# A change to a kernel

A Trainium2 kernel in raw Bass. Each change is traced through the code before it is run; then its result is given, and at the end why.

## The inputs

From the reference program:

~~~python
kernel_name = 'mk_xattn_seq_d2_seqx_r8_94ce6d'
~~~

The reference program's inputs, by name, type and shape:

~~~text
x: float32 [4, 256, 256]
ctx_2048: float32 [4, 256, 256]
mask_BxS2_bf1: bool [4, 256]
L0_xattn_Wq: float32 [256, 256]
L0_xattn_Wk: float32 [256, 256]
L0_xattn_Wv: float32 [256, 256]
L0_xattn_Wo: float32 [256, 256]
L0_xattn_ln_gamma: float32 [256]
L0_xattn_ln_beta: float32 [256]
L0_xattn_gate: float32 [1]
L1_xattn_ln1_scale: float32 [256]
L1_xattn_ln1_offset: float32 [256]
L1_xattn_wq1: float32 [256, 2048]
L1_xattn_bq1: float32 [2048]
L1_xattn_wk1: float32 [256, 2048]
L1_xattn_bk1: float32 [2048]
L1_xattn_wv1: float32 [256, 2048]
L1_xattn_bv1: float32 [2048]
L1_xattn_wo1: float32 [2048, 256]
L1_xattn_bo1: float32 [256]
L1_xattn_bias_k1: float32 [1, 1, 16, 128]
L1_xattn_bias_v1: float32 [1, 1, 16, 128]
L1_xattn_ln2_scale: float32 [256]
L1_xattn_ln2_offset: float32 [256]
L1_xattn_wq2: float32 [256, 2048]
L1_xattn_bq2: float32 [2048]
L1_xattn_wk2: float32 [256, 2048]
L1_xattn_bk2: float32 [2048]
L1_xattn_wv2: float32 [256, 2048]
L1_xattn_bv2: float32 [2048]
L1_xattn_wo2: float32 [2048, 256]
L1_xattn_bo2: float32 [256]
L1_xattn_bias_k2: float32 [1, 1, 16, 128]
L1_xattn_bias_v2: float32 [1, 1, 16, 128]
L1_xattn_ln_mlp_scale: float32 [256]
L1_xattn_ln_mlp_offset: float32 [256]
L1_xattn_w_fc1: float32 [256, 1024]
L1_xattn_b_fc1: float32 [1024]
L1_xattn_w_fc2: float32 [1024, 256]
L1_xattn_b_fc2: float32 [256]
~~~

## The kernel

This version passes the check below. Parts that the changes do not touch are left out, as marked.

~~~python
from contextlib import ExitStack
import numpy as np
import concourse.bass as bass
from concourse import mybir
from concourse.alu_op_type import AluOpType as ALU
ACT = mybir.ActivationFunctionType
F32 = mybir.dt.float32
F32R = mybir.dt.float32r
U8 = mybir.dt.uint8
AX_X = mybir.AxisListType.X
P = 128
BATCH, SEQ, HID = 4, 256, 256
KT = HID // P
ROWS = BATCH * SEQ
RT = ROWS // P
HEADS = 16
EPS = 1e-5
HD0 = HID // HEADS
HG0 = 4
NG0 = HEADS // HG0
SCALE0 = float(HD0) ** -0.5
LAYERS = 2
HD = 128
GH = 2
GROUPS = HEADS // GH
GW = GH * HD
SCALE = float(HD) ** -0.5
TOK = SEQ + 1
KW = SEQ + 2
BWR = HEADS + 2
STEPS = 16
# ... lines 32 to 38 left out
C_V, C_Q, C_K, C_SMALL, C_O, C_BV, C_END = 0, 512, 1024, 1536, 1542, 2054, 2054 + 2 * GH * BWR
C_LN, C_GATE, C_B1, C_MASK, C_COLS = 0, 16, 17, 25, 29
C0_Q, C0_K, C0_V, C0_O, C0_END = 0, 1024, 2048, 2560, 3584
def first_body(j):
    return isinstance(j, int) and j == 0
def build_program(nc, x_rows, x_t, ctx_rows, ctx_t, mask_rows, cols, ident_in, w0, wg, bo18, w2, b2, out):
    with ExitStack() as ctx:
        def sb(name, shape, dt=F32, on=ctx):
            return on.enter_context(nc.sbuf_tensor(name, shape, dt))
        def sem(name):
            return ctx.enter_context(nc.semaphore(name))
        bank = [ctx.enter_context(nc.psum_tensor(f"bank{i}", [P, 512], F32)) for i in range(8)]
        prm = sb("prm", [P, C_COLS])
        ident = sb("ident", [P, P])
        x = sb("x", [P, RT, HID])
        ctxH, ctxL = sb("ctxH", [P, KT, ROWS], F32R), sb("ctxL", [P, KT, ROWS], F32R)
        hH, hL = sb("hH", [P, KT, ROWS], F32R), sb("hL", [P, KT, ROWS], F32R)
        ln_st = sb("ln_st", [P, RT, 6])
        ln_mv = sb("ln_mv", [P, RT, 2])
        ln_sd = sb("ln_sd", [P, RT])
        ln_rs = sb("ln_rs", [P, RT])
# ... lines 60 to 65 stand in the diff
        sm = sb("sm", [P, 4, 2])
        rs = sb("rs", [P, 4, 2])
        l0 = ctx.enter_context(ExitStack())
        w0H, w0L = sb("w0H", [P, C0_END], F32R, l0), sb("w0L", [P, C0_END], F32R, l0)
        q0 = sb("q0", [P, NG0, ROWS], F32, l0)
        k0H, k0L = sb("k0H", [P, NG0, ROWS], F32R, l0), sb("k0L", [P, NG0, ROWS], F32R, l0)
        v0 = sb("v0", [P, RT, HID], F32, l0)
        mask8 = sb("mask8", [P, ROWS], U8, l0)
        maskb = sb("maskb", [P, ROWS], F32, l0)
        maskc = sb("maskc", [P, SEQ], F32, l0)
# ... lines 76 to 101 stand in the diff
        aH, aL = sb("aH", [P, 2, GH, 512], F32R, l1), sb("aL", [P, 2, GH, 512], F32R, l1)
        pr = sb("pr", [P, 2, 2, TOK], F32, l1)
        ptH, ptL = sb("ptH", [P, 2, 512], F32R, l1), sb("ptL", [P, 2, 512], F32R, l1)
        pb = sb("pb", [P, RT, BWR], F32, l1)
        pbT = sb("pbT", [BWR, ROWS], F32, l1)
        bo = sb("bo", [BWR, LAYERS, HID], F32, l1)
        bw = sb("bw", [BWR, HID], F32, l1)
# ... lines 109 to 112 left out
        d_prm, d_ident, d_crows, d_w0, d_xt, d_ct, d_x, d_mask = [
            sem(n) for n in ("d_prm", "d_ident", "d_crows", "d_w0", "d_xt", "d_ct", "d_x", "d_mask")]
        d_wa, d_wo, d_bo, d_w2, d_b2, d_out, d_w0q = [
            sem(n) for n in ("d_wa", "d_wo", "d_bo", "d_w2", "d_b2", "d_out", "d_w0q")]
        ln_stat, ln_agg, ln_sqrt, ln_rcp, ln_xn, ln_tr, ln_y_done, ln_hi, ln_lo = [
            sem(n) for n in ("ln_stat", "ln_agg", "ln_sqrt", "ln_rcp", "ln_xn", "ln_tr", "ln_y_done", "ln_hi", "ln_lo")]
        sp_hi, sp_lo, c_hi, c_lo = sem("sp_hi"), sem("sp_lo"), sem("c_hi"), sem("c_lo")
        mask_s, mask_ready, v0p_zero = sem("mask_s"), sem("mask_ready"), sem("v0p_zero")
        v0_cp = sem("v0_cp")
        gate_t = sem("gate_t")
        pj_mm, pj_hi, pj_lo = sem("pj_mm"), sem("pj_hi"), sem("pj_lo")
        vp_hi, vp_lo, mk_cp = sem("vp_hi"), sem("vp_lo"), sem("mk_cp")
        g_qm, g_s, g_max, g_exp, g_rs, g_norm = [
            sem(n) for n in ("g_qm", "g_s", "g_max", "g_exp", "g_rs", "g_norm")]
        g_t, g_pth, g_ptl, g_pv, g_ah, g_al, g_wo, g_add = [
            sem(n) for n in ("g_t", "g_pth", "g_ptl", "g_pv", "g_ah", "g_al", "g_wo", "g_add")]
        w_hi_b = sem("w_hi_b")
        w_hi, w_v, w_q, w_k, w_o, bv_d = sem("w_hi"), sem("w_v"), sem("w_q"), sem("w_k"), sem("w_o"), sem("bv_d")
        kb_cp, pb_ones = sem("kb_cp"), sem("pb_ones")
# ... lines 132 to 138 left out
        m_whi, m_w, m_xb, f1_mm, f1_gelu, f1_hi, f1_lo, f2_mm, f2_add = [
            sem(n) for n in ("m_whi", "m_w", "m_xb", "f1_mm", "f1_gelu", "f1_hi", "f1_lo", "f2_mm", "f2_add")]
        as_f32 = lambda ap: ap.bitcast(F32)
        def three_passes(pe, dst, lhs, rhs, first, last):
# ... lines 143 to 162 stand in the diff
            if last and k >= 14:
                return {14: (8, 9), 15: (10, 11), 17: (12, 13), 18: (14, 15)}.get(k, ())
            return () if first and k < WO_LAG else (k - WO_LAG,)
        def value_bank(j, m):
            return bank[2] if first_body(j) and m in (1, 3) else bank[6]
        def output_bank(m, last):
            return bank[4] if last and m >= 8 and m % 2 == 1 else bank[7]
# ... lines 170 to 183 stand in the diff
            sp.wait_ge(g_add, 2 * BATCH)
            sp.dma_start(bo[:, :, :], bo18).then_inc(d_bo, 16)
            sp.dma_start(w2raw[:, :], w2).then_inc(d_w2, 16)
            sp.dma_start(b2b[:, :], b2).then_inc(d_b2, 16)
            with sp.Fori(1, LAYERS * GROUPS + 1) as n:
                sp.wait_ge(w_k, n)
                sp.dma_start(stage[:, 0:C_O], wg[n, :, 0:C_O]).then_inc(d_wa, 16)
                sp.wait_ge(w_o, n)
                sp.dma_start(stage[:, C_O:C_END], wg[n, :, C_O:C_END]).then_inc(d_wo, 16)
            for r in range(RT):
                sp.wait_ge(f2_add, r + 1)
                sp.dma_start(out[r * P:(r + 1) * P, :], res[:, r, :]).then_inc(d_out, 16)
            sp.wait_ge(d_out, 16 * RT)
        @block.tensor
        def _(pe):
            def ln_transposes(n, half):
                pe.wait_ge(ln_xn, n * RT + 4 * half + 4)
                for kt in range(KT):
                    for i in range(4):
                        mm = pe.transpose(bank[2 * half + kt][:, i * P:(i + 1) * P], xn[:, 4 * half + i, kt * P:(kt + 1) * P],
# ... lines 204 to 238 stand in the diff
                    c = C0_V + kt * HID
                    r = slice(i * P, i * P + P)
                    mm = three_passes(pe, dst[:, 0:HID], (anH[:, kt, r], anL[:, kt, r]),
                                      (w0H[:, c:c + HID], w0L[:, c:c + HID]), kt == 0, kt == KT - 1)
                mm.then_inc(pj_mm, 1)
            pe.wait_ge(c_lo, 5)
            pe.wait_ge(pj_lo, 16)
            pe.wait_ge(v0_cp, 8)
            def gated_batch(b, first=False, last=False):
                for k in range(HEADS + (TAIL0 if last else 0)):
                    if k < HEADS:
# ... lines 250 to 252 left out
                        for qt in range(2):
                            lhs = q0m[:, k % 4, qt * P:(qt + 1) * P]
                            dst = bank[k % 2][:, qt * SEQ:(qt + 1) * SEQ]
                            pe.matmul(dst, lhs, k0H[:, k // HG0, bass.ds(b * SEQ, SEQ)], start=True, stop=False)
                            mm = pe.matmul(dst, lhs, k0L[:, k // HG0, bass.ds(b * SEQ, SEQ)], start=False, stop=True)
                        mm.then_inc(g_s, 1)
                    c = k + HEADS - WO_LAG0 if k < HEADS else k - WO_LAG0
                    if 0 <= c < 4 and (k >= HEADS or not first):
# ... lines 261 to 263 left out
                        for g in range(2 * half, 2 * half + 2):
                            q = slice(qt * P, (qt + 1) * P)
                            w = C0_O + g * HID
                            mm = three_passes(pe, bank[6 + qt][:, 0:HID], (a0H[:, g, q], a0L[:, g, q]),
                                              (w0H[:, w:w + HID], w0L[:, w:w + HID]), g == 0, g == NG0 - 1)
                        if half == 1:
                            mm.then_inc(g_wo, 1)
                    m = k - PV_LAG0
                    if (m >= 0 or not first) and m < HEADS:
                        n, head = b * HEADS + m, m % HEADS
                        g = head // HG0
                        if head % HG0 == 0:
                            pe.wait_ge(vp_lo, b * NG0 + m // HG0 + 1)
                            if not (first and m < 2 * HG0):
                                pe.wait_ge(g_al, b * NG0 + m // HG0 - 1)
# ... lines 279 to 285 stand in the diff
                        mm.then_inc(g_pv, 1)
                    m = k - T_LAG0
                    if (m >= 0 or not first) and m < HEADS:
                        n = b * HEADS + m
# ... lines 290 to 292 left out
                        for tt in range(2):
                            for qt in range(2):
                                mm = pe.transpose(bank[2 + m % 2][:, tt * SEQ + qt * P:tt * SEQ + (qt + 1) * P],
                                                  p0[:, m % 4, qt, tt * P:(tt + 1) * P], ident[:, :])
                        mm.then_inc(g_t, 1)
            gated_batch(0, first=True)
            with pe.Fori(1, BATCH - 1) as b:
                gated_batch(b)
            gated_batch(BATCH - 1, last=True)
# ... lines 302 to 308 stand in the diff
                    pe.wait_ge(w_v, L * GROUPS + j * 2 + m // 8 + 1)
                if not (first_body(j) and m < 2):
                    before = 1 if first_body(j) and m < 5 else 0
                    pe.wait_ge(v_lo, L * 64 + j * STEPS + m - before)
                r = slice((bp * 4 + m % 4) * P, (bp * 4 + m % 4 + 1) * P)
                for kt in range(KT):
                    mm = three_passes(pe, value_bank(j, m)[:, 0:GW], (ctxH[:, kt, r], ctxL[:, kt, r]),
                                      weights("v", slot, kt * GW, GW), kt == 0, kt == KT - 1)
                mm.then_inc(v_mm, 1)
            def project_qk(L, j, u, is_q):
                slot, bp, h = (u // 4) % 2, (u // 2) % 2, u % 2
                ready, free, done, to = (w_q, q_lo, q_mm, 4) if is_q else (w_k, k_lo, k_mm, 5)
                if is_q and u == 2 and first_body(j):
                    pe.wait_ge(ln_lo, (L + 1) * 4 + 4)
# ... lines 323 to 326 left out
                inH, inL = (hH, hL) if is_q else (ctxH, ctxL)
                r = slice(bp * 512, bp * 512 + 512)
                for kt in range(KT):
                    if is_q and u == 0 and first_body(j):
                        pe.wait_ge(ln_lo, (L + 1) * 4 + kt + 1)
                    mm = three_passes(pe, bank[to][:, :], weights("q" if is_q else "k", slot, kt * GW + h * HD, HD),
# ... lines 333 to 434 left out
            pe.wait_ge(c_lo, 9)
            with pe.Fori(0, LAYERS) as L:
# ... lines 437 to 443 left out
                body(L, 0, first=True)
                with pe.Fori(1, BODIES - 1) as j:
                    body(L, j)
                body(L, BODIES - 1, last=True)
# ... lines 448 to 454 stand in the diff
                    pe.wait_ge(f1_gelu, i - 1)
                for kt in range(KT):
                    if f == 0:
# ... lines 458 to 464 stand in the diff
            for r in range(RT):
                pe.wait_ge(f1_lo, (r // 4 + 1) * FT)
                if r >= 2:
                    pe.wait_ge(f2_add, r - 1)
                for f in range(FT):
                    q = slice(r * P, (r + 1) * P)
                    c = slice(f * HID, (f + 1) * HID)
                    mm = three_passes(pe, bank[6 + r % 2][:, 0:HID], (gH[:, f, q], gL[:, f, q]),
                                      (w2H[:, c], w2L[:, c]), f == 0, f == FT - 1)
                mm.then_inc(f2_mm, 1)
        @block.scalar
        def _(act):
            def load_table(func):
                act.activation(unread[:, :], prm[:, C_MASK:C_MASK + 1], func)
            def ln_sqrts(n, half):
                act.wait_ge(ln_agg, n * 4 + 2 * half + 2)
                h = slice(4 * half, 4 * half + 4)
                act.activation(ln_sd[:, h], ln_sd[:, h], ACT.Sqrt).then_inc(ln_sqrt, 1)
            def ln_his(n, half, kts=range(KT)):
                for kt in kts:
                    u = 2 * half + kt
                    act.wait_ge(ln_tr, n * 4 + u + 1)
                    if not (first_body(n) and half == 0):
                        act.wait_ge(ln_lo, n * 4 + u - 1)
                    act.nop(nofuse=True)
                    c = C_LN + n * 4 + kt
                    act.activation(ln_y[:, kt, :], bank[2 * half + kt][:, :], ACT.Identity, bias=prm[:, bass.ds(c + 2, 1)],
                                   scale=prm[:, bass.ds(c, 1)]).then_inc(ln_y_done, 1)
                    act.wait_ge(ln_y_done, n * 4 + u + 1)
                    dst = (anH if first_body(n) else hH)[:, kt, half * 512:half * 512 + 512]
                    act.activation(dst, ln_y[:, kt, :], ACT.Copy).then_inc(ln_hi, 1)
            def split_his(parts):
# ... lines 497 to 524 stand in the diff
                    if (m >= 0 or not first) and m < HEADS:
                        n = b * HEADS + m
                        act.wait_ge(g_t, n + 1)
                        if not (first and m < 2):
                            act.wait_ge(g_pv, n - 1)
                        act.activation(pt0H[:, m % 2, :], bank[2 + m % 2][:, :], ACT.Copy).then_inc(g_pth, 1)
                    if k < HEADS:
                        n = b * HEADS + k
                        act.wait_ge(g_max, n + 1)
                        if not (first and k < 4):
                            act.wait_ge(g_t, n - 3)
                        for qt in range(2):
                            e = act.activation(p0[:, k % 4, qt, :], s0[:, k % 2, qt, :], ACT.Exp,
                                               bias=nb[:, k % 4, qt:qt + 1], scale=-1.0,
                                               accum_out=sm[:, k % 4, qt:qt + 1])
                        e.then_inc(g_exp, 1)
                    m = k - PV_LAG0
                    if (m >= 0 or not first) and m < HEADS and m % HG0 == HG0 - 1:
                        g = m // HG0
                        act.wait_ge(g_pv, b * HEADS + m + 1)
                        act.activation(a0H[:, g % NG0, :], bank[4 + g % 2][:, 0:SEQ], ACT.Copy).then_inc(g_ah, 1)
                    if k % HG0 == 0 and k < HEADS and not (last and k == 12):
                        g = k // HG0 + 1
                        if not (first and g < NG0):
                            act.wait_ge(g_pv, b * HEADS + 4 * (g - NG0) + 4)
                        spread_v_hi(b + g // NG0, g % NG0)
# ... lines 551 to 556 left out
            def body(L, j, first=False, last=False):
                for k in range(STEPS + (TAIL if last else 0)):
                    if k < STEPS:
# ... lines 560 to 562 left out
                            act.wait_ge(s_pb, L * 64 + j * STEPS + k - 1)
                        for qt in range(2):
                            e = act.activation(pr[:, k % 2, qt, :], bank[qt][:, 0:TOK], ACT.Exp,
# ... lines 566 to 575 stand in the diff
                        act.activation(pbT[:, i * 512:(i + 1) * 512], bank[6][0:BWR, :], ACT.Copy).then_inc(pbt_cp, 1)
                    if (k >= 2 or not first) and k - 2 < STEPS:
                        m = k - 2
                        _, _, h, b = step(m)
                        act.wait_ge(pv_mm, L * 64 + j * STEPS + m + 1)
                        act.activation(aH[:, (m // 4) % 2, h, b * SEQ:(b + 1) * SEQ], bank[3][:, 0:SEQ],
                                       ACT.Copy).then_inc(a_hi, 1)
                    if (k >= 1 or not first) and k - 1 < STEPS:
                        m = k - 1
                        act.wait_ge(t_mm, L * 64 + j * STEPS + m + 1)
                        act.activation(ptH[:, m % 2, :], bank[2][:, :], ACT.Copy).then_inc(pt_hi, 1)
# ... lines 587 to 595 left out
            def project_qk_hi(L, j, u, is_q):
                g, h = (u // 4) % 2, u % 2
                if is_q:
                    act.wait_ge(q_mm, L * 32 + j * 8 + u + 1)
                    act.activation(qH[:, u % 2, :], bank[4][:, :], ACT.Identity,
                                   bias=small[:, g, h:h + 1]).then_inc(q_hi, 1)
                else:
                    act.wait_ge(k_mm, L * 32 + j * 8 + u + 1)
                    act.activation(kH[:, u % 2, :, 0:SEQ], bank[5][:, :].rearrange("p (b t) -> p b t", b=2),
                                   ACT.Identity, bias=small[:, g, 2 + h:3 + h]).then_inc(k_hi, 1)
            with act.Fori(0, LAYERS) as L:
# ... lines 607 to 610 left out
                project_qk_hi(L, 0, 0, False)
                project_v_hi(L, 0, 2)
                project_v_hi(L, 0, 3)
                load_table(ACT.Exp)
                project_qk_hi(L, 0, 0, True)
                body(L, 0, first=True)
# ... lines 617 to 626 stand in the diff
                if i >= 2:
                    act.wait_ge(f1_lo, i - 1)
                act.activation(gel[:, i % 2, :], bank[4 + i % 2][:, :], ACT.Gelu,
                               bias=prm[:, C_B1 + f:C_B1 + f + 1]).then_inc(f1_gelu, 1)
        @block.vector
        def _(dve):
            def ln_stats(n, r, src):
                dve.bn_stats(ln_st[:, r, :], src).then_inc(ln_stat, 1)
            def ln_vars(n, half):
                h = slice(4 * half, 4 * half + 4)
                dve.wait_ge(ln_stat, n * RT + 4 * half + 4)
# ... lines 638 to 643 left out
            def ln_norms(n, half, src):
# ... lines 645 to 648 left out
                for r in range(4 * half, 4 * half + 4):
                    dve.tensor_scalar(xn[:, r, :], src[:, r, :], ln_mv[:, r, 0:1], ln_rs[:, r:r + 1],
                                      ALU.subtract, ALU.mult).then_inc(ln_xn, 1)
            def ln_los(n, half, kts=range(KT)):
                H, Lo = (anH, anL) if first_body(n) else (hH, hL)
                for kt in kts:
                    dve.wait_ge(ln_hi, n * 4 + 2 * half + kt + 1)
                    r = slice(half * 512, half * 512 + 512)
                    dve.tensor_tensor(Lo[:, kt, r], ln_y[:, kt, :], as_f32(H[:, kt, r]),
                                      ALU.subtract).then_inc(ln_lo, 1)
            def split_los(parts, n0):
                for n, (what, c) in enumerate(parts):
# ... lines 661 to 666 stand in the diff
                for r in range(4 * half, 4 * half + 4):
                    ln_stats(0, r, c_rows[:, r, :])
# ... lines 669 to 702 stand in the diff
                dve.tensor_copy(maskc[:, :], maskb[:, bass.ds(b * SEQ, SEQ)]).then_inc(mk_cp, 1)
                dve.wait_ge(mk_cp, b + 1)
                for k in range(HEADS + (TAIL0 if last else 0)):
# ... lines 706 to 781 left out
            def body(L, j, first=False, last=False):
                for k in range(STEPS + (TAIL + 1 if last else 0)):
                    if k < STEPS:
# ... lines 785 to 789 left out
                        dve.tensor_scalar(nb[:, k % 2, :], mx[:, k % 2, :], -SCALE, None,
                                          ALU.mult).then_inc(s_nb, 1)
# ... lines 792 to 794 left out
                        add_output(L, j, m, last)
                    if last and k == 18:
                        ln_norms(L + 2, 0, x)
# ... lines 798 to 811 stand in the diff
                        dve.wait_ge(a_hi, L * 64 + j * STEPS + m + 1)
                        t = slice(b * SEQ, (b + 1) * SEQ)
                        dve.tensor_tensor(aL[:, (m // 4) % 2, h, t], bank[3][:, 0:SEQ],
                                          as_f32(aH[:, (m // 4) % 2, h, t]), ALU.subtract).then_inc(a_lo, 1)
                    if (k >= 1 or not first) and k - 1 < STEPS:
                        m = k - 1
                        dve.wait_ge(pt_hi, L * 64 + j * STEPS + m + 1)
                        dve.tensor_tensor(ptL[:, m % 2, :], bank[2][:, :], as_f32(ptH[:, m % 2, :]),
                                          ALU.subtract).then_inc(pt_lo, 1)
# ... lines 821 to 823 left out
            with dve.Fori(0, LAYERS) as L:
# ... lines 825 to 831 left out
                project_qk_lo(L, 0, 0, True)
                body(L, 0, first=True)
                with dve.Fori(1, BODIES - 1) as j:
# ... lines 835 to 848 stand in the diff
                dve.tensor_copy(gH[:, f, r], gel[:, i % 2, :]).then_inc(f1_hi, 1)
                dve.wait_ge(f1_hi, i + 1)
                dve.tensor_tensor(gL[:, f, r], gel[:, i % 2, :], as_f32(gH[:, f, r]), ALU.subtract).then_inc(f1_lo, 1)
            dve.wait_ge(m_xb, RT)
            for r in range(RT):
                dve.wait_ge(f2_mm, r + 1)
                dve.tensor_tensor(res[:, r, :], bank[6 + r % 2][:, 0:HID], x[:, r, :], ALU.add).then_inc(f2_add, 1)
        @block.gpsimd
        def _(pool):
            def split(src, hi, lo, count, hi_sem, lo_sem):
                pool.tensor_scalar(hi, src, 1.0, 1.0, ALU.mult, ALU.mult).then_inc(hi_sem, 1)
                pool.wait_ge(hi_sem, count)
                pool.nop(nofuse=True)
                return pool.tensor_tensor(lo, src, as_f32(hi), ALU.subtract).then_inc(lo_sem, 1)
            pool.wait_ge(d_w0, 16)
            pool.nop(nofuse=True)
            for i in range(5):
                c = slice(C0_K + i * 512, C0_K + (i + 1) * 512)
                split(w0raw[:, c], w0H[:, c], w0L[:, c], i + 1, c_hi, c_lo)
            pool.wait_ge(d_ct, 16)
            pool.nop(nofuse=True)
            for i in range(4):
# ... lines 871 to 883 stand in the diff
                                   ALU.mult).then_inc(g_qm, 1)
            def gated_batch(b, first=False, last=False):
                for k in range(HEADS + (1 if last else 0)):
                    if k < HEADS and not (last and k + 2 >= HEADS):
                        if not (first and k < 2):
                            pool.wait_ge(g_s, b * HEADS + k - 1)
                            pool.nop(nofuse=True)
                        masked_q(b + (k + 2) // HEADS, (k + 2) % HEADS)
                    m = k - 1
                    if m >= 0 or not first:
                        pool.wait_ge(g_rs, b * HEADS + m + 1)
                        pool.nop(nofuse=True)
                        for qt in range(2):
# ... lines 897 to 921 stand in the diff
                pool.tensor_tensor(bv[:, :], stage[:, C_BV:C_BV + GH * BWR], stage[:, C_BV + GH * BWR:C_END],
                                   ALU.subtract).then_inc(bv_d, 1)
# ... lines 924 to 930 stand in the diff
                pool.nop(nofuse=True)
                if not (first_body(j) and u < 2):
                    pool.wait_ge(s_mm, L * 64 + j * STEPS + 2 * (u - 1))
                pool.nop(nofuse=True)
                for dst, src in ((kH, kbH), (kL, kbL)):
                    t = pool.tensor_copy(dst[:, u % 2, :, SEQ:KW], as_r(src, g, h))
# ... lines 937 to 939 left out
            def body(L, j, first=False, last=False):
                for k in range(STEPS):
                    if k % 2 == 0 and not (last and k // 2 + 1 >= STEPS // 2):
                        key_bias(L, j, k // 2 + 1)
                    slot, bp, h, b = step(k)
# ... lines 945 to 953 left out
                    head = j * 4 + slot * 2 + h
                    pool.tensor_copy(pb[:, rt:rt + 2, bass.ds(head, 1)], pr[:, k % 2, :, SEQ:TOK]).then_inc(s_pb, 1)
                    g = k // 8
                    n = L * GROUPS + j * 2 + g + 1
                    if k % 8 == 0:
                        split_v(n, (g + 1) % 2)
                    if k % 8 == 1:
                        split_q(n, (g + 1) % 2)
                    if k % 8 == 2:
# ... lines 963 to 972 stand in the diff
                with pool.Fori(1, BODIES - 1) as j:
                    body(L, j)
                body(L, BODIES - 1, last=True)
            pool.wait_ge(d_w2, 16)
            pool.nop(nofuse=True)
# ... lines 978 to 983 left out
def _layout(i):
    f = {k: np.asarray(v) for k, v in i.items()}
    x_rows = f["x"].reshape(ROWS, HID)
    ctx_rows = f["ctx_2048"].reshape(ROWS, HID)
# ... lines 988 to 1002 left out
    w0 = np.ascontiguousarray(np.concatenate(
        [twice(f["L0_xattn_Wq"]), twice(f["L0_xattn_Wk"]), _by_partition(f["L0_xattn_Wv"].T), wo], axis=1))
# ... lines 1005 to 1052 left out
~~~

## The check

Each version is built for the chip and then run in the instruction-level simulator with its race detector on. The run must end, and the outputs must be finite and agree with the reference within bounds. A version can fail by a data race, a semaphore race, a deadlock, NaN or inf, wrong values, a read of memory that it has not written, or a refusal by the build. The simulator fills memory that was never written with NaN and refuses most reads of bytes that still belong to an earlier tile.

## Change 1, to the kernel above

~~~diff
--- before.py
+++ after.py
@@ -60,6 +60,14 @@
         xn = sb("xn", [P, RT, HID])
         ln_y = sb("ln_y", [P, 2, 512])
         stage = sb("stage", [P, C_END])
+        early = ctx.enter_context(ExitStack())
+        xt_raw, ct_raw = sb("xt_raw", [P, KT * ROWS], F32, early), sb("ct_raw", [P, KT * ROWS], F32, early)
+        early.close()
+        wH, wL = [sb("wH0", [P, 2048], F32R)], [sb("wL0", [P, 2048], F32R)]
+        small = sb("small", [P, 2, 6])
+        kbH, kbL = sb("kbH", [P, 2, GH], F32R), sb("kbL", [P, 2, GH], F32R)
+        bv = sb("bv", [P, GH * BWR])
+        bvH, bvL = sb("bvH", [P, 2, GH * BWR], F32R), sb("bvL", [P, 2, GH * BWR], F32R)
         unread = sb("unread", [P, 1])
         mx = sb("mx", [P, 2, 2])
         nb = sb("nb", [P, 4, 2])
@@ -76,26 +84,21 @@
         raws = l0.enter_context(ExitStack())
         anH, anL = sb("anH", [P, KT, ROWS], F32R, raws), sb("anL", [P, KT, ROWS], F32R, raws)
         w0raw = sb("w0raw", [P, C0_END], F32, raws)
-        xt_raw = sb("xt_raw", [P, KT * ROWS], F32, raws)
-        ct_raw = sb("ct_raw", [P, KT * ROWS], F32, raws)
         c_rows = sb("c_rows", [P, RT, HID], F32, raws)
         raws.close()
-        v0p = sb("v0p", [P, 2, HEADS, P], F32R, l0)
         a0H, a0L = sb("a0H", [P, NG0, SEQ], F32R, l0), sb("a0L", [P, NG0, SEQ], F32R, l0)
         q0m = sb("q0m", [P, 4, SEQ], F32R, l0)
         s0 = sb("s0", [P, 2, 2, SEQ], F32, l0)
         p0 = sb("p0", [P, 4, 2, SEQ], F32, l0)
         pt0H, pt0L = sb("pt0H", [P, 2, 512], F32R, l0), sb("pt0L", [P, 2, 512], F32R, l0)
         l0.close()
+        v0p = [h[:, :, :].rearrange("p k (a c) -> p (k a) c", c=P) for h in (hH, hL)]
         w2raw = sb("w2raw", [P, FT * HID])
         w2H, w2L = sb("w2H", [P, FT * HID], F32R), sb("w2L", [P, FT * HID], F32R)
         b2b = sb("b2b", [P, HID])
-        wH, wL = sb("wH", [P, 2, 2048], F32R), sb("wL", [P, 2, 2048], F32R)
+        wH.append(sb("wH1", [P, 2048], F32R))
+        wL.append(sb("wL1", [P, 2048], F32R))
         l1 = ctx.enter_context(ExitStack())
-        small = sb("small", [P, 2, 6], F32, l1)
-        kbH, kbL = sb("kbH", [P, 2, GH], F32R, l1), sb("kbL", [P, 2, GH], F32R, l1)
-        bv = sb("bv", [P, GH * BWR], F32, l1)
-        bvH, bvL = sb("bvH", [P, 2, GH * BWR], F32R, l1), sb("bvL", [P, 2, GH * BWR], F32R, l1)
         qH, qL = sb("qH", [P, 2, 512], F32R, l1), sb("qL", [P, 2, 512], F32R, l1)
         kH, kL = sb("kH", [P, 2, 2, KW], F32R, l1), sb("kL", [P, 2, 2, KW], F32R, l1)
         vH, vL = sb("vH", [P, 2, 4, GW], F32R, l1), sb("vL", [P, 2, 4, GW], F32R, l1)
@@ -143,20 +146,21 @@
             pe.matmul(dst, lhs[0], rhs[0], start=first, stop=False)
             pe.matmul(dst, lhs[0], rhs[1], start=False, stop=False)
             return pe.matmul(dst, lhs[1], rhs[0], start=False, stop=last)
-        SPLITS = [("xt", c) for c in range(0, 2048, 512)] + [("w0", c) for c in range(C0_Q, C0_K, 512)]
-        N_SPLIT_Q = len(SPLITS)
+        SPLITS = [("xt", 0), ("xt", ROWS), ("w0", C0_Q), ("w0", C0_Q + 512), ("xt", 512), ("xt", ROWS + 512)]
         def split_aps(what, c):
             if what == "xt":
                 kt, r = divmod(c, ROWS)
                 return xt_raw[:, c:c + 512], hH[:, kt, r:r + 512], hL[:, kt, r:r + 512]
             return w0raw[:, c:c + 512], w0H[:, c:c + 512], w0L[:, c:c + 512]
-        def v0_part(b, g):
-            return v0[:, bass.ds(b * 2, 2), g * HG0 * HD0:(g + 1) * HG0 * HD0].rearrange(
-                "p t (j d) -> p t j d", j=HG0)
-        def v0p_part(g, lo):
-            v = v0p[:, :, g * HG0:(g + 1) * HG0, :].rearrange("p t j c -> p t (j c)")
-            c = lo * HD0
-            return bass.AP(tensor=v.tensor, offset=v.offset + c, ap=[list(v.ap[0]), list(v.ap[1]), [P + 2 * HD0, HG0], [1, HD0]])
+        def projected(i):
+            return bank[4 + i % 4 if i < 8 else (4 + i) % 8]
+        def v0_part(b, t, g):
+            return v0[:, bass.ds(b * 2 + t, 1), g * HG0 * HD0:(g + 1) * HG0 * HD0].rearrange(
+                "p t (j d) -> p (t j) d", j=HG0)
+        def v0p_part(t, g, lo):
+            v = v0p[t][:, g * HG0:(g + 1) * HG0, :]
+            return bass.AP(tensor=v.tensor, offset=v.offset + lo * HD0,
+                           ap=[list(v.ap[0]), [P + 2 * HD0, HG0], [1, HD0]])
         def step(k):
             return (k // 8) % 2, (k // 4) % 2, (k // 2) % 2, k % 2
         def outputs_at(k, first, last):
@@ -170,14 +174,14 @@
         block = ctx.enter_context(nc.Block())
         @block.sync
         def _(sp):
-            sp.dma_start(c_rows[:, :, :], ctx_rows.rearrange("(r p) c -> p r c", p=P)).then_inc(d_crows, 16)
+            sp.dma_start(xt_raw[:, :], x_t).then_inc(d_xt, 16)
+            sp.dma_start(w0raw[:, C0_Q:C0_K], w0[:, C0_Q:C0_K]).then_inc(d_w0q, 16)
+            sp.dma_start(mask8[:, :], mask_rows).then_inc(d_mask, 16)
             sp.dma_start(prm[:, :], cols).then_inc(d_prm, 16)
             sp.dma_start(ident[:, :], ident_in).then_inc(d_ident, 16)
-            sp.dma_start(xt_raw[:, :], x_t).then_inc(d_xt, 16)
-            sp.dma_start(w0raw[:, C0_Q:C0_K], w0[:, C0_Q:C0_K]).then_inc(d_w0q, 16)
+            sp.dma_start(c_rows[:, :, :], ctx_rows.rearrange("(r p) c -> p r c", p=P)).then_inc(d_crows, 16)
             sp.dma_start(w0raw[:, C0_K:C0_END], w0[:, C0_K:C0_END]).then_inc(d_w0, 16)
             sp.dma_start(ct_raw[:, :], ctx_t).then_inc(d_ct, 16)
-            sp.dma_start(mask8[:, :], mask_rows).then_inc(d_mask, 16)
             sp.dma_start(x[:, :, :], x_rows.rearrange("(r p) c -> p r c", p=P)).then_inc(d_x, 16)
             sp.dma_start(stage[:, 0:C_O], wg[0, :, 0:C_O]).then_inc(d_wa, 16)
             sp.dma_start(stage[:, C_O:C_END], wg[0, :, C_O:C_END]).then_inc(d_wo, 16)
@@ -204,35 +208,34 @@
                                           ident[:, :])
                     mm.then_inc(ln_tr, 1)
             def proj_bank(i):
-                if i >= 8:
+                if 4 <= i < 12:
+                    pe.wait_ge(pj_lo, i - 3)
+                elif 12 <= i < 16:
+                    pe.wait_ge(ln_y_done, i - 11)
+                elif i >= 16:
                     pe.wait_ge(pj_lo, i - 7)
-                elif i >= 4:
-                    pe.wait_ge(ln_y_done, i - 3)
-                return bank[(4 + i) % 8]
-            pe.wait_ge(d_ident, 16)
-            ln_transposes(0, 0)
-            ln_transposes(0, 1)
-            pe.wait_ge(sp_lo, N_SPLIT_Q)
-            for i in range(8):
-                g, half = divmod(i, 2)
+                return projected(i)
+            def project(i, c0, inH, inL):
+                half, g = divmod(i % 8, NG0)
                 dst = proj_bank(i)
                 for kt in range(KT):
-                    c = C0_Q + kt * 512 + g * P
+                    c = c0 + kt * 512 + g * P
                     r = slice(half * 512, half * 512 + 512)
                     mm = three_passes(pe, dst[:, :], (w0H[:, c:c + P], w0L[:, c:c + P]),
-                                      (hH[:, kt, r], hL[:, kt, r]), kt == 0, kt == KT - 1)
+                                      (inH[:, kt, r], inL[:, kt, r]), kt == 0, kt == KT - 1)
                 mm.then_inc(pj_mm, 1)
+            for half in range(2):
+                pe.wait_ge(sp_lo, 4 + 2 * half)
+                for g in range(NG0):
+                    project(half * NG0 + g, C0_Q, hH, hL)
+                if half == 0:
+                    pe.wait_ge(d_ident, 16)
+                ln_transposes(0, half)
             pe.wait_ge(c_lo, 3)
-            pe.wait_ge(ln_lo, 4)
-            for i in range(8):
-                g, half = divmod(i, 2)
-                dst = proj_bank(8 + i)
-                for kt in range(KT):
-                    c = C0_K + kt * 512 + g * P
-                    r = slice(half * 512, half * 512 + 512)
-                    mm = three_passes(pe, dst[:, :], (w0H[:, c:c + P], w0L[:, c:c + P]),
-                                      (anH[:, kt, r], anL[:, kt, r]), kt == 0, kt == KT - 1)
-                mm.then_inc(pj_mm, 1)
+            for half in range(2):
+                pe.wait_ge(ln_lo, 2 + 2 * half)
+                for g in range(NG0):
+                    project(8 + half * NG0 + g, C0_K, anH, anL)
             for i in range(RT):
                 dst = proj_bank(16 + i)
                 for kt in range(KT):
@@ -279,7 +282,7 @@
                         pe.wait_ge(g_ptl, n + 1)
                         for tt in range(2):
                             for i, src in enumerate((pt0H, pt0L)):
-                                mm = pe.matmul(bank[4 + g % 2][:, 0:SEQ], v0p[:, tt, head, :],
+                                mm = pe.matmul(bank[4 + g % 2][:, 0:SEQ], v0p[tt][:, head, :],
                                                src[:, head % 2, tt * SEQ:(tt + 1) * SEQ],
                                                start=(head % HG0 == 0 and tt == 0 and i == 0),
                                                stop=(head % HG0 == HG0 - 1 and tt == 1 and i == 1))
@@ -302,7 +305,7 @@
             pe.wait_ge(g_add, 2 * BATCH)
             def weights(part, slot, c, n):
                 o = {"v": 0, "q": 512, "k": 1024, "o": 1536}[part] + c
-                return wH[:, slot, o:o + n], wL[:, slot, o:o + n]
+                return wH[slot][:, o:o + n], wL[slot][:, o:o + n]
             def project_v(L, j, m):
                 slot, bp = (m // 8) % 2, (m // 4) % 2
                 if m % 8 == 0:
@@ -448,7 +451,7 @@
             ln_transposes(LAYERS + 1, 0)
             pe.wait_ge(w_o, LAYERS * GROUPS + 1)
             for i in range(2 * FT):
-                if i == 2:
+                if i == 4:
                     ln_transposes(LAYERS + 1, 1)
                 half, f = divmod(i, FT)
                 if i >= 2:
@@ -458,7 +461,7 @@
                         pe.wait_ge(ln_lo, (LAYERS + 1) * 4 + 2 * half + kt + 1)
                     c = slice(kt * FF + f * P, kt * FF + (f + 1) * P)
                     r = slice(half * 512, half * 512 + 512)
-                    mm = three_passes(pe, bank[4 + i % 2][:, :], (wH[:, 0, c], wL[:, 0, c]),
+                    mm = three_passes(pe, bank[4 + i % 2][:, :], (wH[0][:, c], wL[0][:, c]),
                                       (hH[:, kt, r], hL[:, kt, r]), kt == 0, kt == KT - 1)
                 mm.then_inc(f1_mm, 1)
             pe.wait_ge(m_w, 4)
@@ -497,28 +500,34 @@
                 for what, c in parts:
                     src, hi, _ = split_aps(what, c)
                     act.activation(hi, src, ACT.Copy).then_inc(sp_hi, 1)
-            act.wait_ge(d_prm, 16)
-            act.activation(prm[:, C_GATE:C_GATE + 1], prm[:, C_GATE:C_GATE + 1], ACT.Tanh).then_inc(gate_t, 1)
-            ln_sqrts(0, 0)
-            ln_sqrts(0, 1)
+            def project_hi(i):
+                act.wait_ge(pj_mm, i + 1)
+                half, g = divmod(i % 8, NG0)
+                dst = (q0 if i < 8 else k0H)[:, g, half * 512:half * 512 + 512]
+                act.activation(dst.bitcast(F32R), projected(i)[:, :], ACT.Copy).then_inc(pj_hi, 1)
             act.wait_ge(d_xt, 16)
             act.wait_ge(d_w0q, 16)
             split_his(SPLITS)
-            ln_his(0, 0)
-            ln_his(0, 1)
-            for i in range(24):
+            act.wait_ge(d_prm, 16)
+            ln_sqrts(0, 0)
+            ln_sqrts(0, 1)
+            act.activation(prm[:, C_GATE:C_GATE + 1], prm[:, C_GATE:C_GATE + 1], ACT.Tanh).then_inc(gate_t, 1)
+            for half in range(2):
+                for g in range(NG0):
+                    project_hi(half * NG0 + g)
+                ln_his(0, half)
+            for i in range(8, 16):
+                project_hi(i)
+            for i in range(16, 24):
                 act.wait_ge(pj_mm, i + 1)
-                src = bank[(4 + i) % 8]
-                if i < 16:
-                    g, half = divmod(i % 8, 2)
-                    dst = (q0 if i < 8 else k0H)[:, g, half * 512:half * 512 + 512]
-                    act.activation(dst.bitcast(F32R), src[:, :], ACT.Copy).then_inc(pj_hi, 1)
-                else:
-                    act.activation(v0[:, i - 16, :], src[:, 0:HID], ACT.Copy).then_inc(v0_cp, 1)
+                act.activation(v0[:, i - 16, :], projected(i)[:, 0:HID], ACT.Copy).then_inc(v0_cp, 1)
+            load_table(ACT.Exp)
             act.wait_ge(v0p_zero, 1)
             act.wait_ge(v0_cp, 8)
             def spread_v_hi(b, g):
-                act.activation(v0p_part(g, 0), v0_part(b, g), ACT.Copy).then_inc(vp_hi, 1)
+                for t in range(2):
+                    a = act.activation(v0p_part(t, g, 0), v0_part(b, t, g), ACT.Copy)
+                a.then_inc(vp_hi, 1)
             def gated_batch(b, first=False, last=False):
                 for k in range(HEADS + (TAIL0 if last else 0)):
                     m = k - T_LAG0
@@ -566,10 +575,10 @@
                                                bias=nb[:, k % 2, qt:qt + 1], scale=SCALE,
                                                accum_out=sm[:, k % 2, qt:qt + 1])
                         e.then_inc(s_exp, 1)
+                    if k < STEPS and not (last and k // 2 + 1 >= STEPS // 2):
+                        project_qk_hi(L, j, k // 2 + 1, k % 2 == 0)
                     if first and k < KT:
                         ln_his(L + 1, 1, (k,))
-                    if k < STEPS and not (last and k // 2 + 1 >= STEPS // 2):
-                        project_qk_hi(L, j, k // 2 + 1, k % 2 == 0)
                     if last and k in (13, 17):
                         i = (k - 13) // 4
                         act.wait_ge(pbt_mm, L * 2 + i + 1)
@@ -617,10 +626,10 @@
                 with act.Fori(1, BODIES - 1) as j:
                     body(L, j)
                 body(L, BODIES - 1, last=True)
+            ln_his(LAYERS + 1, 0)
             ln_sqrts(LAYERS + 1, 1)
-            ln_his(LAYERS + 1, 0)
             for i in range(2 * FT):
-                if i == 2:
+                if i == 4:
                     ln_his(LAYERS + 1, 1)
                 f = i % FT
                 act.wait_ge(f1_mm, i + 1)
@@ -661,6 +670,23 @@
                     src, hi, lo = split_aps(what, c)
                     dve.wait_ge(sp_hi, n0 + n + 1)
                     dve.tensor_tensor(lo, src, as_f32(hi), ALU.subtract).then_inc(sp_lo, 1)
+            def project_lo(i):
+                half, g = divmod(i % 8, NG0)
+                r = slice(half * 512, half * 512 + 512)
+                dve.wait_ge(pj_hi, i + 1)
+                if i < 8:
+                    dve.tensor_tensor(q0[64:P, g, r], projected(i)[64:P, :], q0[64:P, g, r],
+                                      ALU.subtract).then_inc(pj_lo, 1)
+                else:
+                    dve.tensor_tensor(k0L[:, g, r], projected(i)[:, :], as_f32(k0H[:, g, r]),
+                                      ALU.subtract).then_inc(pj_lo, 1)
+            split_los(SPLITS, 0)
+            dve.wait_ge(d_mask, 16)
+            dve.tensor_copy(maskb[:, :], mask8[:, :]).then_inc(mask_s, 1)
+            dve.wait_ge(mask_s, 1)
+            dve.tensor_scalar(maskb[:, :], maskb[:, :], 1.0, 3.0e38, ALU.subtract, ALU.mult).then_inc(mask_s, 1)
+            dve.wait_ge(mask_s, 2)
+            dve.tensor_scalar(maskb[:, :], maskb[:, :], 10.0, None, ALU.mult).then_inc(mask_ready, 1)
             dve.wait_ge(d_prm, 16)
             dve.wait_ge(d_crows, 16)
             for half in range(2):
@@ -669,34 +695,21 @@
                 ln_vars(0, half)
             ln_norms(0, 0, c_rows)
             ln_norms(0, 1, c_rows)
-            split_los(SPLITS, 0)
-            ln_los(0, 0)
-            ln_los(0, 1)
-            for i in range(16):
-                src = bank[(4 + i) % 8]
-                g, half = divmod(i % 8, 2)
-                r = slice(half * 512, half * 512 + 512)
-                dve.wait_ge(pj_hi, i + 1)
-                if i < 8:
-                    dve.tensor_tensor(q0[64:P, g, r], src[64:P, :], q0[64:P, g, r],
-                                      ALU.subtract).then_inc(pj_lo, 1)
-                else:
-                    dve.tensor_tensor(k0L[:, g, r], src[:, :], as_f32(k0H[:, g, r]),
-                                      ALU.subtract).then_inc(pj_lo, 1)
-            dve.wait_ge(d_mask, 16)
-            dve.tensor_copy(maskb[:, :], mask8[:, :]).then_inc(mask_s, 1)
-            dve.wait_ge(mask_s, 1)
-            dve.reciprocal(maskb[:, :], maskb[:, :]).then_inc(mask_s, 1)
-            dve.wait_ge(mask_s, 2)
-            dve.tensor_scalar(maskb[:, :], maskb[:, :], -1.0, 1.0, ALU.mult, ALU.add).then_inc(mask_ready, 1)
+            for half in range(2):
+                for g in range(NG0):
+                    project_lo(half * NG0 + g)
+                ln_los(0, half)
+            for i in range(8, 16):
+                project_lo(i)
             dve.wait_ge(mask_ready, 1)
             dve.wait_ge(d_x, 16)
             dve.wait_ge(gate_t, 1)
             dve.wait_ge(v0_cp, 8)
             def spread_v_lo(b, g):
                 dve.wait_ge(vp_hi, b * NG0 + g + 1)
-                dve.tensor_tensor(v0p_part(g, 1), v0_part(b, g), as_f32(v0p_part(g, 0)),
-                                  ALU.subtract).then_inc(vp_lo, 1)
+                for t in range(2):
+                    a = dve.tensor_tensor(v0p_part(t, g, 1), v0_part(b, t, g), as_f32(v0p_part(t, g, 0)), ALU.subtract)
+                a.then_inc(vp_lo, 1)
             def gated_batch(b, first=False, last=False):
                 if not first:
                     dve.wait_ge(g_max, b * HEADS)
@@ -798,14 +811,14 @@
                     if k < STEPS:
                         dve.wait_ge(s_exp, L * 64 + j * STEPS + k + 1)
                         dve.reciprocal(rs[:, k % 2, :], sm[:, k % 2, :]).then_inc(s_rs, 1)
-                    if first and k < KT:
-                        ln_los(L + 1, 1, (k,))
                     if k < STEPS and k % 8 == 0:
                         dve.wait_ge(bw_mm, L * GROUPS + j * 2 + k // 8 + 1)
                         other = bo[:, L, :] if first and k == 0 else bw[:, :]
                         dve.tensor_tensor(bw[:, :], bank[7][0:BWR, 0:HID], other, ALU.add).then_inc(bw_add, 1)
                     if k < STEPS and not (last and k // 2 + 1 >= STEPS // 2):
                         project_qk_lo(L, j, k // 2 + 1, k % 2 == 0)
+                    if first and k < KT:
+                        ln_los(L + 1, 1, (k,))
                     if (k >= 2 or not first) and k - 2 < STEPS:
                         m = k - 2
                         _, _, h, b = step(m)
@@ -835,14 +848,14 @@
                     body(L, j)
                 body(L, BODIES - 1, last=True)
                 ln_vars(L + 2, 1)
+            ln_los(LAYERS + 1, 0)
             ln_norms(LAYERS + 1, 1, x)
-            ln_los(LAYERS + 1, 0)
             dve.wait_ge(d_b2, 16)
             for i in range(2 * FT):
-                if i == 2:
+                if i == 4:
                     ln_los(LAYERS + 1, 1)
-                if 4 <= i < 4 + RT:
-                    dve.tensor_tensor(x[:, i - 4, :], x[:, i - 4, :], b2b[:, :], ALU.add).then_inc(m_xb, 1)
+                if 6 <= i < 6 + RT:
+                    dve.tensor_tensor(x[:, i - 6, :], x[:, i - 6, :], b2b[:, :], ALU.add).then_inc(m_xb, 1)
                 half, f = divmod(i, FT)
                 r = slice(half * 512, half * 512 + 512)
                 dve.wait_ge(f1_gelu, i + 1)
@@ -871,13 +884,11 @@
                 kt, r = divmod(i * 512, ROWS)
                 split(ct_raw[:, i * 512:(i + 1) * 512], ctxH[:, kt, r:r + 512], ctxL[:, kt, r:r + 512],
                       i + 6, c_hi, c_lo)
-            pool.wait_ge(sp_lo, N_SPLIT_Q)
-            pool.wait_ge(pj_mm, 24)
-            pool.wait_ge(c_lo, 9)
+            pool.wait_ge(pj_mm, 8)
             pool.nop(nofuse=True)
-            pool.memset(as_f32(v0p[:, :, :, :]), 0.0).then_inc(v0p_zero, 1)
-            pool.wait_ge(pj_lo, 8)
-            pool.nop(nofuse=True)
+            for t in range(2):
+                z = pool.memset(as_f32(v0p[t]), 0.0)
+            z.then_inc(v0p_zero, 1)
             def masked_q(b, k):
                 pool.tensor_tensor(q0m[:, k % 4, :], q0[:, k // HG0, bass.ds(b * SEQ, SEQ)],
                                    prm[:, C_MASK + k % HG0:C_MASK + k % HG0 + 1].to_broadcast([P, SEQ]),
@@ -897,25 +908,16 @@
                             t = pool.tensor_scalar(p0[:, m % 4, qt, :], p0[:, m % 4, qt, :], rs[:, m % 4, qt:qt + 1],
                                                    1.0, ALU.mult, ALU.mult)
                         t.then_inc(g_norm, 1)
-            masked_q(0, 0)
-            masked_q(0, 1)
-            gated_batch(0, first=True)
-            with pool.Fori(1, BATCH - 1) as b:
-                gated_batch(b)
-            gated_batch(BATCH - 1, last=True)
-            pool.wait_ge(g_add, 2 * BATCH)
-            pool.nop(nofuse=True)
-            pool.memset(pb[:, :, HEADS:BWR], 1.0).then_inc(pb_ones, 1)
             def split_v(n, g):
                 pool.wait_ge(d_wa, n * 16 + 16)
                 pool.nop(nofuse=True)
                 pool.tensor_copy(small[:, g, :], stage[:, C_SMALL:C_O])
                 split(stage[:, C_SMALL + 4:C_O], kbH[:, g, :], kbL[:, g, :], n * 6 + 1, w_hi, w_hi_b)
-                split(stage[:, C_V:C_Q], wH[:, g, 0:512], wL[:, g, 0:512], n * 6 + 2, w_hi, w_v)
+                split(stage[:, C_V:C_Q], wH[g][:, 0:512], wL[g][:, 0:512], n * 6 + 2, w_hi, w_v)
             def split_q(n, g):
-                split(stage[:, C_Q:C_K], wH[:, g, 512:1024], wL[:, g, 512:1024], n * 6 + 3, w_hi, w_q)
+                split(stage[:, C_Q:C_K], wH[g][:, 512:1024], wL[g][:, 512:1024], n * 6 + 3, w_hi, w_q)
             def split_k(n, g):
-                split(stage[:, C_K:C_SMALL], wH[:, g, 1024:1536], wL[:, g, 1024:1536], n * 6 + 4, w_hi, w_k)
+                split(stage[:, C_K:C_SMALL], wH[g][:, 1024:1536], wL[g][:, 1024:1536], n * 6 + 4, w_hi, w_k)
             def split_o(n, g):
                 pool.wait_ge(d_wo, n * 16 + 16)
                 pool.nop(nofuse=True)
@@ -924,7 +926,22 @@
                 pool.wait_ge(bv_d, n + 1)
                 pool.nop(nofuse=True)
                 split(bv[:, :], bvH[:, g, :], bvL[:, g, :], n * 6 + 5, w_hi, w_hi_b)
-                split(stage[:, C_O:C_BV], wH[:, g, 1536:2048], wL[:, g, 1536:2048], n * 6 + 6, w_hi, w_o)
+                split(stage[:, C_O:C_BV], wH[g][:, 1536:2048], wL[g][:, 1536:2048], n * 6 + 6, w_hi, w_o)
+            split_v(0, 0)
+            pool.wait_ge(pj_lo, 8)
+            pool.nop(nofuse=True)
+            masked_q(0, 0)
+            masked_q(0, 1)
+            split_q(0, 0)
+            gated_batch(0, first=True)
+            with pool.Fori(1, BATCH - 1) as b:
+                gated_batch(b)
+            gated_batch(BATCH - 1, last=True)
+            split_k(0, 0)
+            split_o(0, 0)
+            pool.wait_ge(g_add, 2 * BATCH)
+            pool.nop(nofuse=True)
+            pool.memset(pb[:, :, HEADS:BWR], 1.0).then_inc(pb_ones, 1)
             def key_bias(L, j, u):
                 g, h = (u // 4) % 2, u % 2
                 pool.wait_ge(w_hi_b, L * GROUPS * 2 + j * 4 + (u // 4) * 2 + 1)
@@ -963,10 +980,6 @@
                         split_k(n, (g + 1) % 2)
                     if k % 8 == 6:
                         split_o(n, (g + 1) % 2)
-            split_v(0, 0)
-            split_q(0, 0)
-            split_k(0, 0)
-            split_o(0, 0)
             with pool.Fori(0, LAYERS) as L:
                 key_bias(L, 0, 0)
                 body(L, 0, first=True)
~~~

### Trace

1. Hunks in order.
 - Allocation: `xt_raw`, `ct_raw` become an early region, closed and followed by `wH0`, `wL0`, `small`, `kbH`…`bvL`.
 - `v0p` leaves l0 and becomes views of `hH` and `hL`; `wH`/`wL` become two-entry lists.
 - SPLITS is reordered; `projected(i)` picks the projection banks; `v0_part`/`v0p_part` work per t.
 - DMA order on sync changes: xt, w0q and mask go first.
 - PE: projections run half-major, Q half 0 before `ln_transposes(0, 0)`; the bank waits change.
 - PE: weight indexing, and the final `i == 4` for the second transposes.
 - ACT: `project_hi`, order of the preamble, an Exp table load, two-part spread; order inside body and at the tail.
 - DVE: `project_lo`, mask arithmetic moved and altered, two-part spread, tail order, `m_xb` shifted by 2.
 - Pool: waits before the memset go from pj_mm 24, c_lo 9 and sp_lo to pj_mm 8; weight splits are hoisted ahead of and between the gated work.

2. Early region. `xt_raw` is 2048 × 4 = 8192 B and `ct_raw` the same; `wH0` and `wL0` are 8192 B each, so `wH0` lies on `xt_raw` and `wL0` on `ct_raw`, with `small` beginning beyond both. Can `split_v(0, 0)` overwrite a live raw? Pool passes `pool.wait_ge(pj_mm, 8)`; PE projects 4 to 7 only after sp_lo 6, so ACT and DVE have finished `xt_raw`. `ct_raw` is read by Pool's own splits; each core serves its own 16 partitions in order, and `pool.wait_ge(hi_sem, count)` for w_hi stands before the first `wL` write. Closed.

3. Projection banks. i = 0..3 use 4..7 and 4..7 reuse them. i = 8..11 give (4+i)%8 = 4..7; 12..15 give 0..3; 16..23 give 4..7 and 0..3. `pe.wait_ge(pj_lo, i - 3)` at i = 4 wants 1, the release of i = 0; at i = 11 it wants 8, the release of i = 7. At i = 12, ln_y_done 1 releases bank 0; at 15, ln_y_done 4 releases bank 3. At i = 16, pj_lo 9 releases i = 8; at 23, pj_lo 16 releases i = 15. DVE reads the transpose result only through `ln_y`, so ln_y_done is the right release. Closed.

4. Does the preamble deadlock? ACT splits, takes the square roots, then Q half 0, then `ln_his(0, 0)`. DVE does split, mask, stats, norms, then `project_lo(0..3)`, `ln_los(0, 0)`. PE's `ln_transposes(0, 0)` needs ln_xn 4, which DVE gives before any project_lo. ACT's u = 2 needs ln_lo 1, given by `ln_los(0, 0)`, which precedes project_lo(4) on DVE. sp_lo 4 covers SPLITS 0..3 (both kt of half 0 and both w0 pieces). No cycle.

5. Mask. For m = 1: (0)·3e38 = 0, then 0. For m = 0: -3e38·10 = -inf, the same value that 1 - 1/0 gave. Nothing new enters.

6. `v0p` on `hH`/`hL`. The memset follows pj_mm 8; all Q projections have then read `hH` and `hL`, and DVE's split reads are covered by sp_lo 6. Per t, 16 heads × 128 columns = 2048 = KT·ROWS, so the views match. Spread writers wait `v0p_zero`, through vp_hi for DVE. Closed; later writers of `hH` follow in lines left out.

7. The l0 overlay now that `v0p` is gone. Inside raws: `anH` occupies offsets 0–8191, `anL` 8192–16383, `w0raw` 16384–30719, `c_rows` 30720–38911. After `raws.close()`: `a0H` 4·256·4 = 4096 B at 0–4095, `a0L` 4096–8191, `q0m` 4·256·4 = 4096 B at 8192–12287, `s0` 12288–16383, `p0` 16384–24575, `pt0H` 24576–28671, `pt0L` 28672–32767. In the old layout the 16384 B of `v0p` covered `anH` and `anL`, and `q0m` lay beyond them. Now `q0m` lies exactly on `anL[:, 0, :]`.

8. Who orders the first write of `q0m`? Pool runs `split_v(0, 0)`, `pool.wait_ge(pj_lo, 8)`, `masked_q(0, 0)`, `masked_q(0, 1)`. The first writes `q0m[:, 0, :]`, 1024 B, which is `anL[:, 0, 0:256]`; the second takes `anL[:, 0, 256:512]`. `anL` is read by PE in `project(8 + half * NG0 + g, C0_K, anH, anL)` for i = 8..15 and in the V loop for i = 16..23, finishing at pj_mm 24. Does pj_lo 8 imply that? pj_lo counts 0..7 for Q and 8..15 for K: the value 8 means only `project_lo(7)` has completed, and no K projection need have started.

9. Other waits Pool passes before that write: d_w0, c_hi, d_ct, pj_mm 8, d_wa, w_hi counts from its own splits, pj_lo 8. None comes from a K or V matmul. The removed `pool.wait_ge(pj_mm, 24)` was the one that did. PE's waits on Pool (c_lo 3, c_lo 5) are met by weight splits before the masked writes, and put PE after Pool's splits, not Pool after PE's reads. The printed `masked_q` body has no wait of its own. The engines are independent and meet only through semaphores, as the Trainium skill's architecture page says, so slow Pool work cannot order the pair.

10. The writer side: `ln_los(0, 0)` writes `anL[:, 0:2, 0:512]` after project_lo(3), before project_lo(7) on DVE, so this write precedes pj_lo 8. The PE reads, first pieces at i = 8..11 and again at i = 16..19, remain unordered with the Pool writes. If Pool comes first, `anL`'s low part becomes a masked query and K or V values go wrong.

11. Remaining overlays. `a0H` on `anH` is written by ACT after g_pv, and `s0` on the second part of `anL` follows g_s; PE produces both after the V loop, so these close. `p0` on `w0raw` follows g_max, after all splits. `pt0L` follows g_t. The tail's `i == 4` and `m_xb` from 6 only defer work. Hoisted `split_k`/`split_o` write `wH[0]`, disjoint from l0.

12. Weighing: the missing edge between Pool's `q0m` writes and PE's `anL` reads exists on every schedule and involves two engines on the same SBUF bytes, in the preamble. Wrong values would be a possible consequence, depending on timing; the race detector is expected to report the unordered pair first.

Verdict before the run: it fails with a data race (chance of passing: 5 in 100).

### Result

The version failed with a data race.

~~~text
RaceCondition: Single-core race (core 0)
WRITE(q0m) without proper synchronization with prior op READ(anL) which is PE instruction #84, but this WRITE is only synchronized with PE instructions through #56.
Prior Instruction I-203 :  PE Matmult out=[dt.float32@bank7_set:[[512, 128], [1, 512]]] in=[dt.float32r@anL_set:[[2048, 128], [1, 512]], dt.float32r@w0H_set+1408:[[3584, 128], [1, 128]]] start_tensor_calc=False stop_tensor_calc=False tile_size=(128, 128) tile_position=(0, 0) 
Current Instruction I-7910 :  PL TensorTensor out=[dt.float32r@q0m_set:[[1024, 128], [1, 256]]] in=[dt.float32@q0_set:[[4096, 128], [1, 256]], dt.float32@prm_set+25:[[29, 128], [0, 256]]] op=AluOpType.mult  update:S[g_qm]++1
~~~

## Trying a fix

Steps 8 and 9 found this fault: `WRITE(q0m)` at I-7910 is `masked_q(0, 0)`, and PE instruction #84, I-203, is a `READ(anL)`; Pool is synchronized with PE only through #56. A repair has to place the end of the K and V projections, `pj_mm` 24, before that write.

~~~diff
--- before.py
+++ after.py
@@ -929,4 +929,5 @@
                 split(stage[:, C_O:C_BV], wH[g][:, 1536:2048], wL[g][:, 1536:2048], n * 6 + 6, w_hi, w_o)
             split_v(0, 0)
+            pool.wait_ge(pj_mm, 24)
             pool.wait_ge(pj_lo, 8)
             pool.nop(nofuse=True)
~~~

`pj_mm` reaches 24 after the last V projection, so every `anL` read precedes `q0m`. The memset and `split_v(0, 0)` stay early. The new risk is a cycle: PE needs `c_lo` 3, probably up to 9 in left-out lines, all issued by Pool earlier; ACT and DVE need only `v0p_zero`, also earlier. No count changes. A second race on the new overlays could have been hidden, but the orders traced through PE cover them. Chance of passing: 90 in 100.

The patched version passed the check.

The pass confirms the cause: Pool now waits for the last K and V read of `anL`. The patch cures the fault but gives up the overlap of the first masked queries and `split_q(0, 0)` with those projections. The wait is not the only repair, as "has to" in the forecast would have it: a layout with `q0m` on the raw Q weights could keep the overlap. The forecast guessed at left-out lines: the printed `pe.wait_ge(c_lo, 9)` and `pe.wait_ge(c_lo, 5)` both follow the V loop, and ACT waits for `v0p_zero` only after issuing its `v0` copies. The patched version was not run on a chip.

## Why change 1 failed

A first write to reused bytes has to be ordered after their last earlier read or write; a count that ends with the Q projections says nothing of K and V. The Trainium skill's architecture page says that engines synchronize only through semaphores, so a chip is exposed too. Before the change, `v0p` covered `anL`, `q0m` lay on `w0raw`, and Pool waited for pj_mm 24. Wrong values are possible there; the changed version was not run on a chip.

The trace in hindsight. The forecast was right, by the real cause. Steps 7, 8 and 9 decided it and hold: the byte offsets, the meaning of pj_lo 8 and the removed wait. Step 10 treats the DVE writes of `ln_los(0, 0)` only. `ln_los(0, 1)` follows project_lo(7), so its write to `anL[:, 0, 512:1024]` was also unordered with the queries of heads 2 and 3; the restored wait covers it, since the K projections wait for ln_lo 4. Step 11 rested partly on left-out lines, among them the DVE writes of `s0` and `pt0L`, and step 6 left later writers of `hH` open. The patched version keeps those overlays and the `v0p` views, so its pass supports both steps in the simulator. Since Pool now starts the masked queries after the V projections, the pass does not test the overlays of step 11 with the earlier start.

To carry over. When a buffer leaves a reused region, recompute the byte offsets of everything allocated after it. Then, and also whenever a wait is weakened, check that each first write is ordered after the last earlier read or write of the bytes it covers.
